# A change to a kernel

A Trainium2 kernel in raw Bass. Each change is traced through the code before it is run; then its result is given, and at the end why.

## The inputs

From the reference program:

~~~python
kernel_name = 'mk_prb_d2_jaxref_r4_4eaf77'
~~~

The reference program's inputs, by name, type and shape:

~~~text
L0_attn_x: float32 [8, 512, 256]
L0_attn_W_qkv: float32 [256, 768]
L0_attn_b_qkv: float32 [768]
L0_ffn_centroids: float32 [8, 256]
L0_ffn_ln_g: float32 [8, 256]
L0_ffn_ln_b: float32 [8, 256]
L0_ffn_w1: float32 [8, 1024, 256]
L0_ffn_b1: float32 [8, 1024]
L0_ffn_w2: float32 [8, 256, 1024]
L0_ffn_b2: float32 [8, 256]
L1_attn_Wqkv_w: float32 [768, 256]
L1_attn_Wqkv_b: float32 [768]
L1_attn_conv_w: float32 [256, 256, 3]
L1_attn_conv_b: float32 [256]
L1_attn_out_w: float32 [256, 256]
L1_attn_out_b: float32 [256]
L1_ffn_U1: float32 [256, 64]
L1_ffn_V1: float32 [64, 1024]
L1_ffn_b1: float32 [1024]
L1_ffn_U2: float32 [1024, 64]
L1_ffn_V2: float32 [64, 256]
L1_ffn_b2: float32 [256]
~~~

## The kernel

This version passes the check below. Parts that the changes do not touch are left out, as marked.

~~~python
import concourse.bass as bass
from concourse import mybir
from contextlib import ExitStack
F32 = mybir.dt.float32
BF = mybir.dt.bfloat16
I32 = mybir.dt.int32
U32 = mybir.dt.uint32
ALU = mybir.AluOpType
ACT = mybir.ActivationFunctionType
AX = mybir.AxisListType
NB = 8
NT = 32
NE = 8
TM = 39
EPS = 1e-5
NEG = -(2.0 ** 127)
DOWN = dict(base=0, pattern=[[-1, 128]], channel_multiplier=1)
QP, KP = (0, 0, 0, 1, 1, 2), (0, 1, 2, 0, 1, 0)
class Waits:
    def __init__(self, engine):
        self.engine = engine
        self.passed = {}
    def wait_ge(self, sem, value):
        if value > self.passed.get(sem.name, 0):
            self.passed[sem.name] = value
            self.engine.wait_ge(sem, value)
class Unit:
    def __init__(self, n, kind, b, c):
        self.n, self.kind, self.b, self.c = n, kind, b, c
        self.causal = kind > 0
        self.buf = n % 3
        self.fill = n // 3 + 1
def layer1_order():
    order, a1, a2 = [], 0, 0
    while a2 < NB:
        if a1 < NB and a1 < a2 + 2:
            order += [(1, a1, 0), (1, a1, 1)]
            a1 += 1
        else:
            order += [(2, a2, 0), (2, a2, 1)]
            a2 += 1
    return order
UNITS0 = [Unit(n, 0, n // 2, n % 2) for n in range(16)]
UNITS1 = [Unit(n, kind, b, c) for n, (kind, b, c) in enumerate(layer1_order(), 16)]
NUM = {(u.kind, u.b, u.c): u.n for u in UNITS0 + UNITS1}
QK = {}
for _u in UNITS0 + UNITS1:
    for _z in ((0, 1) if _u.kind < 2 else (0,)):
        QK[_u.n, _z] = len(QK) + 1
VN = {}
for _u in UNITS0 + UNITS1:
    if _u.kind < 2:
        VN[_u.kind, _u.b, _u.c] = len(VN) + 1
BEFORE_K = {}
_last = None
for _u in UNITS0 + UNITS1:
    if _u.kind < 2:
        BEFORE_K[_u.n], _last = _last, _u
def packs_of(u):
    if u.causal:
        return [(0, (0, 1, 2, 3)), (1, (0, 1)), (1, (2, 3))] + [(qb, (j,)) for j in range(4) for qb in (2, 3)]
    return [(qb, (j,)) for j in range(4) for qb in range(4)]
def s1_uses(u):
    return 2 * (len(packs_of(u)) + 1)
S1_BASE = {}
_n = 0
for _u in UNITS0 + UNITS1:
    S1_BASE[_u.n] = _n
    _n += s1_uses(_u)
LAYER1 = S1_BASE[16]
GROUPS = ((0,), (1, 2, 3), (4, 5, 6, 7))
GROUP = {_b: _i for _i, _g in enumerate(GROUPS) for _b in _g}
def s1_bank(k):
    return k % 2 if k < LAYER1 else (k - LAYER1 + 1) % 3
def exps_of(u, kb):
    return (4, 4, 2, 1)[kb] if u.causal else 4
def exps_before(u, g, kb):
    before = 512 + 22 * (u.n - 16) if u.causal else 32 * u.n
    return before + sum(exps_of(u, k % 4) for k in range(4 * g + kb))
TOPS = {}
_n = 0
for _u in UNITS0:
    for _g in range(2):
        TOPS[_u.n, _g] = _n + len(packs_of(_u))
        _n += len(packs_of(_u)) + 1
for _u in UNITS1:
    for _g in range(2):
# ... lines 88 to 94 stand in the diff
    while any(live):
        for z, (g, every) in enumerate(lanes):
            if live[z] and k % every == 0:
                try:
                    next(g)
                except StopIteration:
                    live[z] = False
        k += 1
def none():
    return iter(())
def steps(n):
    for _ in range(n):
        yield
def weave(e, *lanes):
    if e.counts is None:
        COUNTS.append([sum(1 for _ in g) + 1 for g in lanes])
        return
    counts = e.counts.pop(0)
    order = sorted(((i + 0.5) / n, z) for z, n in enumerate(counts) for i in range(n))
    for _, z in order:
        next(lanes[z], None)
def take(lane, n):
    for _ in range(n):
        if next(lane, 0) == 0:
            return
        yield
def chain(*lanes):
    for lane in lanes:
        yield from lane
def layer0(e):
    u = UNITS0
    weave(e, chain(e.norms(0), e.project_unit(u[0]), e.project_unit(u[1]), e.affinities(0), steps(20)),
          chain(steps(24), e.norms(1), e.affinities(1)), e.bias2())
    e.attention_init()
    weave(e, e.maxp(u[0]), chain(e.norms(2), e.affinities(2)), chain(e.twices(0), e.twices(1), e.twices(2)))
    first, second = e.experts(0), e.experts(1)
    for i in range(16):
        lanes = [e.expp(u[i])]
        if i < 15:
            lanes.append(e.maxp(u[i + 1]))
        if i < 14:
            lanes.append(e.pre0(u[i + 2]))
        if i < NB:
            lanes.append(e.base(i))
        if i == 0:
            lanes += [chain(e.route(), e.scatter()), e.weights(0)]
        if 1 <= i < 8:
            lanes.append(take(first, 34 if i < 7 else 60))
        if i == 8:
            lanes.append(e.weights(1))
        if 9 <= i < 15:
            lanes.append(take(second, 34 if i < 14 else 60))
        weave(e, *lanes)
    e.layer0_end()
def ffn(e):
    e.ffn_begin()
    interleave([(e.gathers(0), 1)])
    interleave([(e.gathers(1), 1), (e.joined(0), 1)])
    e.ffn_parts()
    for b in range(-1, NB - 2):
        lanes = [(e.far(b), 1)] if b >= 0 else []
        if b >= 1:
            lanes.append((e.tail(b - 1), 1))
        lanes.append((e.near(b + 1), 2))
        if b < 1:
            lanes.append((e.gathers(b + 3), 1))
        for z in {-1: (1,), 0: (2, 3)}.get(b, (b + 3,)):
            if z < NB:
                lanes.append((e.joined(z), 1))
        if 0 <= b and b + 4 < NB:
            lanes.append((e.gathers(b + 4), 1))
        if b >= 0:
            lanes.append((e.ones_rows(b), 4))
        if b == NB - 3:
            lanes.append((e.pre1(UNITS1[0]), 1))
        interleave(lanes)
    interleave([(e.far(NB - 2), 1), (e.tail(NB - 3), 1), (e.near(NB - 1), 2), (e.pre1(UNITS1[1]), 1)])
    e.causal_masks()
    interleave([(e.far(NB - 1), 1), (e.tail(NB - 2), 1)])
    last = e.tail(NB - 1)
# ... lines 175 to 186 left out
class Memory:
    def __init__(self, nc, ctx):
# ... lines 189 to 209 left out
        self.MB = [ps("Ma"), ps("Mb"), self.S1[2]]
# ... lines 211 to 229 left out
        self.cT = NM[:, 2048:3076].rearrange("p (c n) -> p c n", c=2)
# ... lines 231 to 248 left out
        self.xTd = nc.dram_tensor("xTd", (NB, 128, 2, 512), F32).ap()
# ... lines 250 to 324 left out
class Signals:
    def __init__(self, nc, ctx):
# ... lines 327 to 331 left out
        self.d_x = [sem(f"d_x{b}") for b in range(NB)]
# ... lines 333 to 381 left out
        self.ct_mm, self.ct_done = sem("ct_mm"), sem("ct_done")
# ... lines 383 to 385 left out
class Engine:
# ... lines 387 to 449 left out
    def base(self, b):
# ... lines 451 to 453 left out
        yield from steps(16)
    def add_norm(self, b, k): pass
    def pre0(self, u):
# ... lines 457 to 459 left out
        yield from self.project_unit(u)
        yield from steps(9)
# ... lines 462 to 473 left out
    def bias2(self):
        return steps(3)
    def route(self):
        self.route_bank = self.bank()
        yield from self.routing()
    def routing(self):
        return steps(46)
    def scatter(self):
        return steps(32)
    def experts(self, p):
        self.experts_begin(p)
        self.fetch(p, 0)
        self.fetch(p, 1)
        yield
        yield from self.lead(p, 0)
        yield from self.rise(p, 0)
        yield from self.lead(p, 1)
        if p == 0:
            self.fetch(p, 2)
        for t in range(TM):
            ahead = t + 3 - p
            if ahead < TM:
                self.fetch(p, ahead)
            self.turn(p, t, self.bank())
            yield
            if t + 1 < TM:
                yield from self.rise(p, t + 1)
            if t + 2 < TM:
                yield from self.lead(p, t + 2)
            i = self.bank()
            for h in range(2):
                self.down(p, t, h, i)
                yield
    def lead(self, p, t):
        if p == 0:
            self.head(t, self.bank())
            yield
    def rise(self, p, t):
        i = self.bank()
        for c in range(2):
            self.up(p, t, c, i)
            yield
    def experts_begin(self, p): pass
    def fetch(self, p, t): pass
    def head(self, t, i): pass
    def up(self, p, t, c, i): pass
    def turn(self, p, t, i): pass
    def down(self, p, t, h, i): pass
    def maxp(self, u):
        return self.maxima(u) if u.causal else self.maxp0(u)
    def maxp0(self, u):
        return steps(s1_uses(u))
    def maxima(self, u):
        for g in range(2):
            for qb, js in packs_of(u):
                self.top(u, g, qb, js)
                next(self.chain, None)
                yield
            self.chain = self.shift(u, g)
        if u.n == 47:
            yield from self.chain
    def shift(self, u, g):
        yield
        yield
        self.turn_m(u, g)
        self.split_m(u, g)
        yield
        self.rows(u, g)
        yield
    def top(self, u, g, qb, js): pass
    def turn_m(self, u, g): pass
    def split_m(self, u, g): pass
    def rows(self, u, g): pass
    def gathers(self, b):
        return steps(4)
    def joined(self, b):
        return steps(18)
    def near(self, b):
        return steps(4)
    def far(self, b):
        return steps(8)
    def tail(self, b):
        return steps(4)
    def ones_rows(self, b):
# ... lines 558 to 606 stand in the diff
    def part(self, u, z, k): pass
    def high1(self, u, z): pass
    def rest(self, u, z): pass
    def fan1(self, u, z): pass
    def values(self, u): pass
    def turn_c(self, u, c): pass
    def keep_c(self, u, c): pass
    def convolve(self, u, i): pass
    def fin1(self, u):
        if u.kind != 2 or u.c != 1:
            return
        yield from steps(6)
        for c in range(2):
            self.turn_f(u, c)
            yield
            self.keep_f(u, c)
            yield
        yield from steps(4)
        for h in range(2):
            self.out(u, h)
            yield
            self.add_out(u, h)
            yield
        self.store(u)
    def turn_f(self, u, c): pass
    def keep_f(self, u, c): pass
    def out(self, u, h): pass
    def add_out(self, u, h): pass
    def store(self, u): pass
    def expp(self, u):
        if u.causal:
            yield from self.exponentials(u)
            return
        for g in range(2):
            for kb in range(4):
                for j0 in range(4):
                    self.scores(u, g, kb, j0, 1, 0)
                    if self.late is not None and j0 >= 1:
                        yield from self.finish()
                    yield
                self.late = (u, g, kb)
        if u.n == 15:
            yield from self.finish()
    def exponentials(self, u):
        for g in range(2):
            for kb in range(4):
                n0 = 128 * kb
                per = (1, 1, 2, 4)[kb]
                for j0 in range(0, 4, per):
                    self.scores(u, g, kb, j0, per, n0)
                    self.products()
                    yield
                self.due.append([2, u, g, kb])
        if u.n == 47:
            for _ in range(8):
                self.products()
                yield
    def products(self):
        for d in self.due:
            d[0] -= 1
        while self.due and self.due[0][0] == 0:
            _, u, g, kb = self.due.pop(0)
            self.product(u, g, kb)
            if kb == 3:
                self.closing = self.close1(u, g)
        next(self.closing, None)
    def close1(self, u, g):
        yield
        self.copy_o(u, g)
        yield
        yield
        self.turn_o(u, g)
        yield
        self.divide(u, g)
        yield
    def copy_o(self, u, g): pass
    def turn_o(self, u, g): pass
    def divide(self, u, g): pass
    def finish(self):
        (u, g, kb), self.late = self.late, None
        self.product(u, g, kb)
        if kb == 3:
            yield
            yield from self.close(u, g)
    def scores(self, u, g, kb, j0, per, n0): pass
    def product(self, u, g, kb): pass
    def close(self, u, g):
        return steps(1)
class TensorE(Engine):
# ... lines 696 to 699 left out
    def mbank(self, i, sem, value):
        if self.mfree[i] is not None:
            self.e.wait_ge(*self.mfree[i])
        self.mfree[i] = (sem, value)
        return self.m.MB[i]
# ... lines 705 to 709 left out
    def turn_x(self, b, c, i):
        e, m, s = self.e, self.m, self.s
        M = self.mbank(i, s.xT_done, 2 * b + c + 1)
# ... lines 713 to 715 left out
    def affinity(self, b, i):
        e, m, s = self.e, self.m, self.s
        M = self.mbank(i, s.af_done, b + 1)
# ... lines 719 to 726 left out
    def project0(self, u, z, i):
# ... lines 728 to 733 left out
        if z < 2:
            M = self.mbank(i, s.rr_done, QK[u.n, z])
            self.query_key(u, z, m.xTb, M)
        else:
            M = self.mbank(i, s.v_done, VN[0, u.b, u.c])
# ... lines 739 to 783 left out
    def s1_free(self, k):
# ... lines 785 to 788 left out
        if k == LAYER1 + 2:
            e.wait_ge(s.qs_done, NB)
# ... lines 791 to 829 left out
    def turn_o(self, u, g):
        e, m, s = self.e, self.m, self.s
        M = self.mbank(1, s.ctx_done, 2 * (u.n - 16) + g + 1)
# ... lines 833 to 836 left out
    def routing(self):
        e, m, s = self.e, self.m, self.s
        yield from steps(8)
        M = self.mbank(self.route_bank, s.counts, 1)
# ... lines 841 to 845 left out
        yield from steps(38)
# ... lines 847 to 850 left out
    def head(self, t, i):
        e, m, s = self.e, self.m, self.s
        self.regs[t] = self.raw.value_load(m.texp[0:1, t:t + 1], min_val=0, max_val=NE - 1)
        M = self.mbank(i, s.hT_done, t + 1)
# ... lines 855 to 859 left out
    def up(self, p, t, c, i):
        e, m, s = self.e, self.m, self.s
        n = p * TM + t
        if c == 0:
            if p:
                self.regs[t] = self.raw.value_load(m.texp[0:1, t:t + 1], min_val=0, max_val=NE - 1)
            self.mbank(i, s.up_done, n + 1)
# ... lines 867 to 870 left out
        z = self.nc.tensor.matmul(m.MB[i][:, :], m.hT[t % 2][:, c, :],
# ... lines 872 to 874 left out
    def turn(self, p, t, i):
        e, m, s = self.e, self.m, self.s
        n = p * TM + t
        M = self.mbank(i, s.turn_done, n + 1)
# ... lines 879 to 883 left out
    def down(self, p, t, h, i):
        e, m, s = self.e, self.m, self.s
        n = p * TM + t
        if h == 0:
            self.mbank(i, s.y_done, n + 1)
            e.wait_ge(s.turn_done, n + 1)
        M = m.MB[i]
# ... lines 891 to 905 left out
        e.wait_ge(s.y_done, 2 * TM)
        e.wait_ge(*self.mfree[2])
    def near(self, b):
        e, m, s = self.e, self.m, self.s
        for c in range(2):
            M = self.mbank(0, s.nT_done, 2 * b + c + 1)
            e.wait_ge(s.xn_done, NB + b + 1)
            self.turn4(M, m.XN[b % 2], c).then_inc(s.nT_mm, 1)
            yield
        M = self.mbank(0, s.p_res, b + 1)
        e.wait_ge(s.nT_done, 2 * b + 2)
        e.wait_ge(s.d_l1, 144)
        for cc in range(2):
            t = self.nc.tensor.matmul(M[:, :], m.U1[:, cc, :], m.XT[:, cc, 512 * b:512 * b + 512],
                                      start=(cc == 0), stop=(cc == 1))
        t.then_inc(s.p_mm, 1)
        yield
        yield
    def far(self, b):
        e, m, s = self.e, self.m, self.s
        p = m.PT[b % 2]
        e.wait_ge(s.p_lo, b + 1)
        e.wait_ge(s.p_dup, b + 1)
        e.wait_ge(s.v1_parts, 1)
        for f in range(8):
            k = 8 * b + f
            if k >= 3:
                e.wait_ge(s.gelu, k - 2)
            for z, (vv, pp) in enumerate(((m.VA, 0), (m.VA, 1), (m.VB, 2))):
                t = self.nc.tensor.matmul(m.hb[k % 3][:, :], vv[:, f * 128:(f + 1) * 128], p[:, pp, :],
                                          start=(z == 0), stop=(z == 2))
            t.then_inc(s.v1_mm, 1)
            if f % 2 == 1 and f >= 3:
                self.second(b, f - 3)
                self.second(b, f - 2)
            yield
    def second(self, b, f):
        e, m, s = self.e, self.m, self.s
        k, h = 8 * b + f, f % 2
        e.wait_ge(s.gelu, k + 1)
        if f < 2 and b >= 2:
            e.wait_ge(s.qs_done, b - 1)
        self.nc.tensor.matmul(m.qb[b % 2][64 * h:64 * h + 64, :], m.U2[:, f, :], m.HT[k % 4],
                              start=(f < 2), stop=(f >= 6), skip_group_check=True).then_inc(s.u2_mm, 1)
    def tail(self, b):
        e, m, s = self.e, self.m, self.s
        self.second(b, 6)
        self.second(b, 7)
        yield
        yield
        for h in range(2):
            M = self.mbank(1, s.y2_add, 2 * b + h + 1)
            e.wait_ge(s.qs_done, b + 1)
            for k in range(2):
                t = self.nc.tensor.matmul(
                    M[:, k * 256:(k + 1) * 256], m.QS[b % 2][:, (2 * h + k) * 128:(2 * h + k + 1) * 128], m.V2,
                    start=True, stop=True)
            t.then_inc(s.y2_mm, 1)
            yield
    def part(self, u, z, k):
        e, m, s, b = self.e, self.m, self.s, u.b
        xT = m.XT[:, :, 512 * b:512 * b + 512]
        i = bank_of(u, z)
        if k == 0:
            e.wait_ge(s.d_l2, 96)
            e.wait_ge(s.nT_done, 2 * b + 2)
            self.mbank(i, *((s.rr_done, QK[u.n, z]) if z < 2 else (s.v_done, VN[1, b, u.c])))
        M = m.MB[i]
        if z < 2:
            off = 256 * z + 128 * u.c
            t = self.nc.tensor.matmul(M[:, :], m.WQ[:, k, off:off + 128], xT[:, k, :], start=(k == 0), stop=(k == 1))
            if k == 1:
                t.then_inc(s.qk_mm, 1)
        else:
            off = 512 + 128 * u.c
            for cc in range(2):
                t = self.nc.tensor.matmul(
                    M[:, k * 128:(k + 1) * 128], xT[:, cc, k * 128:(k + 1) * 128], m.WQ[:, cc, off:off + 128],
                    start=(cc == 0), stop=(cc == 1))
            if k == 3:
# ... lines 986 to 992 stand in the diff
        e, m, s, b, c = self.e, self.m, self.s, u.b, u.c
        if i == 0:
            self.mbank(0, s.rr_done, QK[u.n, 0])
            e.wait_ge(s.ct_done, 2 * b + 2)
            e.wait_ge(s.pads, 1)
        k, cc = i // 2, i % 2
        t = self.nc.tensor.matmul(m.MB[0][:, :], m.CW[:, i, c * 128:c * 128 + 128], m.cT[:, cc, k:k + 512],
                                  start=(i == 0), stop=(i == 5))
        if i == 5:
            t.then_inc(s.qk_mm, 1)
    def layer1_init(self):
        e, s = self.e, self.s
        e.wait_ge(s.gelu, 64)
        e.wait_ge(s.qs_done, NB)
    def turn_f(self, u, c):
        e, m, s, b = self.e, self.m, self.s, u.b
        M = self.mbank(1, s.ft_done, 2 * b + c + 1)
        e.wait_ge(s.ctx_done, 2 * (u.n - 16) + 2)
        self.turn4(M, m.CTX[2], c).then_inc(s.ft_mm, 1)
    def out(self, u, h):
        e, m, s, b = self.e, self.m, self.s, u.b
        M = self.mbank(0, s.out_add, 2 * b + h + 1)
        e.wait_ge(s.ft_done, 2 * b + 2)
        for k in range(2):
            for cc in range(2):
                t = self.nc.tensor.matmul(
                    M[:, k * 256:(k + 1) * 256], m.c2T[:, cc, (2 * h + k) * 128:(2 * h + k + 1) * 128],
                    m.OW[:, cc, :], start=(cc == 0), stop=(cc == 1))
        t.then_inc(s.out_mm, 1)
class VectorE(Engine):
    def begin(self):
        nc, e, m, s = self.nc, self.e, self.m, self.s
        self.own = 0
        self.s1 = 0
        self.rstds = 0
        nc.vector.memset(m.bt, 0.0).then_inc(s.b_zero, 1)
        for ka in m.KA:
            nc.vector.memset(ka[96:99, :, :], 1.0)
        for t in m.V0:
            nc.vector.memset(t[:, :, :, 16:17], 1.0)
        nc.vector.memset(m.PV[:, :], 0.0).then_inc(s.att_ready, 1)
    def mark(self, instruction):
        instruction.then_inc(self.s.v_own, 1)
        self.own += 1
        return self.own
    def moments(self, t):
        m = self.m
        a = self.mark(self.nc.vector.bn_stats(m.sts[:, t, :], m.X[:, t, :]))
        self.e.wait_ge(self.s.v_own, a)
        return self.mark(self.nc.vector.bn_aggr(m.mv[:, t, :], m.sts[:, t, :]))
    def stats(self, b, k):
        self.e.wait_ge(self.s.d_x[b], 16)
        self.last = self.moments(4 * b + k)
    def seed0(self, i, j):
        nc, e, m, s, mark = self.nc, self.e, self.m, self.s, self.mark
        lo, hi = 4 * GROUPS[i][0], 4 * GROUPS[i][-1] + 4
        nu, w, y = m.nu[:, lo:hi], m.nt[:, lo:hi], (m.rs, m.rs2)[j][:, lo:hi]
        if j == 0:
            e.wait_ge(s.v_own, self.last)
            a = mark(nc.vector.tensor_scalar(nu, m.mv[:, lo:hi, 1], EPS, None, ALU.add))
            e.wait_ge(s.v_own, a)
        else:
            e.wait_ge(s.nu0, i + 1)
        a = mark(nc.vector.tensor_scalar(w.bitcast(I32), nu.bitcast(I32), 1, None, ALU.arith_shift_right))
        e.wait_ge(s.v_own, a)
        nc.vector.tensor_scalar(y.bitcast(I32), w.bitcast(I32), -1.0, 1597463007.0,
                                ALU.mult, ALU.add).then_inc(s.seed0[j], 1)
    def normal(self, b, k):
        e, m, s, t = self.e, self.m, self.s, 4 * b + k
        e.wait_ge(s.rstd0[0], GROUP[b] + 1)
        if b >= 2:
            e.wait_ge(s.xT_mm, 2 * b - 2)
        x = self.nc.vector.tensor_scalar(m.xn[b % 2][:, k, :], m.X[:, t, :], m.mv[:, t, 0:1], m.rs[:, t:t + 1],
                                         ALU.subtract, ALU.mult)
        if k == 3:
            x.then_inc(s.xn_done, 1)
    def affinity(self, b, i):
        m, s = self.m, self.s
        self.e.wait_ge(s.af_mm, b + 1)
        self.nc.vector.tensor_copy(m.AF[:, 4 * b:4 * b + 4, :],
                                   m.MB[i][:, 0:32].rearrange("p (k e) -> p k e", k=4)).then_inc(s.af_done, 1)
    def seed(self, var, y, lo, hi, after):
# ... lines 1075 to 1088 left out
        yield from steps(3)
        return n
    def norm(self, b, xn):
# ... lines 1092 to 1096 left out
        n = yield from self.seed(m.mv[:, 4 * b:4 * b + 4, 1], m.rs[:, 4 * b:4 * b + 4], 4 * b, 4 * b + 4, a)
# ... lines 1098 to 1112 left out
    def project0(self, u, z, i):
        m = self.m
        if z < 2:
            self.residue(u, z, m.MB[i], m.BQK[:, 2 * z + u.c:2 * z + u.c + 1])
        else:
            self.value(u, m.MB[i])
# ... lines 1119 to 1155 left out
        M = m.S1[s1_bank(k)]
# ... lines 1157 to 1185 left out
    def divide(self, u, g):
        nc, e, m, s = self.nc, self.e, self.m, self.s
        i = 2 * (u.n - 16) + g
        mo = m.MB[1][:, :].rearrange("p (k j d) -> p k j d", k=4, j=4)
# ... lines 1190 to 1219 left out
    def routing(self):
# ... lines 1221 to 1229 left out
        e.wait_ge(s.af_done, NB)
        e.wait_ge(s.xT_mm, 2 * NB)
        e.wait_ge(s.d_h0, 16 * NB)
# ... lines 1233 to 1256 left out
        a1 = mark(v.tensor_copy(flat(m.wi), m.MB[self.route_bank][:, 0:256]))
        v.tensor_copy(flat(m.tot), m.MB[self.route_bank][:, 256:512]).then_inc(s.counts, 1)
# ... lines 1259 to 1352 left out
    def head(self, t, i):
# ... lines 1354 to 1360 left out
        for c in range(2):
            y = nc.vector.tensor_scalar(
                m.hT[t % 2][:, c, :], m.MB[i][:, c * 128:(c + 1) * 128],
                m.GB[:, bass.ds(r, 1), c:c + 1], m.GB[:, bass.ds(r, 1), 2 + c:3 + c], ALU.mult, ALU.add)
        y.then_inc(s.hT_done, 1)
    def joined(self, b):
# ... lines 1367 to 1381 left out
        yield from self.norm(b, m.XN[b % 2])
    def ffn_parts(self):
# ... lines 1384 to 1403 left out
        v.memset(m.cT[:, :, 0:1], 0.0)
        v.memset(m.cT[:, :, 513:514], 0.0).then_inc(s.pads, 1)
    def near(self, b):
# ... lines 1407 to 1413 left out
        nc.vector.tensor_tensor(m.Pr, m.MB[0][:, :], p[:, 0, :], ALU.subtract).then_inc(s.p_res, 1)
# ... lines 1415 to 1422 left out
    def tail(self, b):
# ... lines 1424 to 1426 left out
        for h in range(2):
            tg = m.X[:, 4 * b + 2 * h:4 * b + 2 * h + 2, :]
            e.wait_ge(s.y2_mm, 2 * b + h + 1)
            e.wait_ge(s.xn_done, NB + b + 1)
            nc.vector.tensor_tensor(tg, tg, m.MB[1][:, :].rearrange("p (k n) -> p k n", k=2),
# ... lines 1432 to 1440 left out
    def layer1_init(self):
        nc, e, m, s = self.nc, self.e, self.m, self.s
        e.wait_ge(s.y2_mm, 2 * NB)
        e.wait_ge(s.qs_done, NB)
        nc.vector.memset(m.KA[0][96:99, :, :], 1.0)
        nc.vector.memset(m.PV[:, :], 0.0).then_inc(s.att_ready, 1)
    def rest(self, u, z):
        m, c = self.m, u.c
        if u.kind == 1:
            self.residue(u, z, m.MB[bank_of(u, z)], m.BQK[:, 2 * z + c:2 * z + c + 1])
        else:
            self.residue(u, z, m.MB[0], m.CB[:, c:c + 1])
    def values(self, u):
        self.value(u, self.m.MB[bank_of(u, 2)])
    def add_out(self, u, h):
# ... lines 1456 to 1459 left out
        nc.vector.tensor_tensor(tg, tg, m.MB[0][:, :].rearrange("p (k n) -> p k n", k=2),
                                ALU.add).then_inc(s.out_add, 1)
class ScalarE(Engine):
    def begin(self):
        self.s2 = 0
    def turn_x(self, b, c, i):
# ... lines 1466 to 1473 left out
        self.nc.scalar.copy(m.xTb[:, c, :], m.MB[i][:, :]).then_inc(s.xT_done, 1)
# ... lines 1475 to 1496 left out
    def project0(self, u, z, i):
        m = self.m
        if z < 2:
            self.high(u, z, m.MB[i], m.BQK[:, 2 * z + u.c:2 * z + u.c + 1])
# ... lines 1501 to 1514 left out
        before = BEFORE_K[u.n] if z else (UNITS0 + UNITS1)[u.n - 1] if u.n else None
# ... lines 1516 to 1521 left out
    def scores(self, u, g, kb, j0, per, n0):
# ... lines 1523 to 1529 left out
        elif u.causal:
            e.wait_ge(s.x2_base, NB)
            e.wait_ge(s.p_mm, NB)
# ... lines 1533 to 1538 left out
    def copy_o(self, u, g):
# ... lines 1540 to 1543 left out
        nc.scalar.copy(m.O[:, :], m.PV[:, :]).then_inc(s.pv_read, 1)
# ... lines 1545 to 1552 left out
    def routing(self):
# ... lines 1554 to 1557 left out
        yield from steps(45)
    def experts_begin(self, p):
        e, s = self.e, self.s
        e.wait_ge(s.tex, 1)
        e.wait_ge(s.d_h0, 16 * NB)
        e.wait_ge(s.d_b1, 16)
        if p == 0:
            self.regs = {}
    def up(self, p, t, c, i):
        e, m, s, n = self.e, self.m, self.s, p * TM + t
        if c == 0:
            return
        self.regs[t] = self.raw.value_load(m.texp[0:1, t:t + 1], min_val=0, max_val=NE - 1)
        e.wait_ge(s.up_mm, n + 1)
        if n >= 2:
            e.wait_ge(s.turn_mm, n - 1)
        self.nc.scalar.copy(m.AA[n % 2], m.MB[i][:, :]).then_inc(s.up_done, 1)
    def turn(self, p, t, i):
        e, m, s, n = self.e, self.m, self.s, p * TM + t
        e.wait_ge(s.turn_mm, n + 1)
        if n:
            e.wait_ge(s.y_mm, n)
        for k in range(4):
            x = self.nc.scalar.activation(
                m.AT[:, k, :], m.MB[i][:, k * 128:(k + 1) * 128], ACT.Relu,
                bias=m.B1T[:, bass.ds(self.regs[t], 1), 4 * p + k:4 * p + k + 1])
        x.then_inc(s.turn_done, 1)
    def down(self, p, t, h, i):
        e, m, s, n = self.e, self.m, self.s, p * TM + t
        if h == 0:
            return
        e.wait_ge(s.y_mm, n + 1)
        if n >= 2:
            sems, before = (s.d_y, n - 2) if n - 2 < TM else (s.d_ya, n - 2 - TM)
            e.wait_ge(sems[before % 2], 16 * (before // 2 + 1))
        self.nc.scalar.copy(m.Y[n % 2], m.MB[i][:, 0:256]).then_inc(s.y_done, 1)
    def ffn_begin(self):
        self.e.wait_ge(self.s.pv_mm, 128)
    def near(self, b):
        nc, e, m, s = self.nc, self.e, self.m, self.s
        p = m.PT[b % 2]
        for c in range(2):
            e.wait_ge(s.nT_mm, 2 * b + c + 1)
            nc.scalar.copy(m.XT[:, c, 512 * b:512 * b + 512], m.MB[0][:, :]).then_inc(s.nT_done, 1)
            yield
        e.wait_ge(s.p_mm, b + 1)
        if b >= 2:
            e.wait_ge(s.v1_mm, 8 * b - 8)
        nc.scalar.copy(p[:, 0, :], m.MB[0][:, :]).then_inc(s.p_hi, 1)
        yield
        yield
        e.wait_ge(s.p_hi, b + 1)
        nc.scalar.copy(p[64:128, 2, :], p[64:128, 0, :]).then_inc(s.p_dup, 1)
    def far(self, b):
        nc, e, m, s = self.nc, self.e, self.m, self.s
        for f in range(8):
            k = 8 * b + f
            e.wait_ge(s.v1_mm, k + 1)
            if k >= 4:
                e.wait_ge(s.u2_mm, k - 3)
            nc.scalar.activation(m.HT[k % 4], m.hb[k % 3][:, :], ACT.Gelu_apprx_tanh,
                                 bias=m.FBI[:, f:f + 1]).then_inc(s.gelu, 1)
            yield
    def tail(self, b):
        e, m, s = self.e, self.m, self.s
        e.wait_ge(s.u2_mm, 8 * b + 8)
        if b >= 2:
            e.wait_ge(s.y2_mm, 2 * b - 2)
        self.nc.scalar.copy(m.QS[b % 2], m.qb[b % 2][:, :]).then_inc(s.qs_done, 1)
        yield from steps(4)
    def high1(self, u, z):
        m, c = self.m, u.c
        self.e.wait_ge(self.s.d_l2, 96)
        if u.kind == 1:
            self.high(u, z, m.MB[bank_of(u, z)], m.BQK[:, 2 * z + c:2 * z + c + 1])
        else:
            self.high(u, z, m.MB[0], m.CB[:, c:c + 1])
    def keep_c(self, u, c):
        e, m, s, b = self.e, self.m, self.s, u.b
        e.wait_ge(s.ct_mm, 2 * b + c + 1)
# ... lines 1638 to 1644 stand in the diff
        if b:
            e.wait_ge(s.out_mm, 2 * b)
        self.nc.scalar.copy(m.c2T[:, c, :], m.MB[1][:, :]).then_inc(s.ft_done, 1)
class GpSimdE(Engine):
    def begin(self):
        g, e, m, s = self.nc.gpsimd, self.e, self.m, self.s
        self.own = 0
        self.rstds = 0
        self.idle = set()
        g.memset(m.ident[:, :], 0.0).then_inc(s.consts, 1)
        e.wait_ge(s.consts, 1)
        g.affine_select(out=m.ident[:, :], in_=m.ident[:, :], compare_op=ALU.not_equal, fill=1.0,
                        **DOWN).then_inc(s.consts, 1)
        for t, pattern, cm in ((m.io8, [[1, NE]], 0), (m.ioT, [[1, TM]], 0), (m.tok, [[128, NT]], 1)):
            g.iota(t[:, :], pattern=pattern, base=0, channel_multiplier=cm,
                   allow_small_or_imprecise_dtypes=True).then_inc(s.consts, 1)
        g.memset(m.z39[:, :], 0).then_inc(s.consts, 1)
        g.iota(m.pid[:, :], pattern=[[0, 1]], base=0, channel_multiplier=1,
               allow_small_or_imprecise_dtypes=True).then_inc(s.consts, 1)
    def mark(self, instruction):
        instruction.then_inc(self.s.g_own, 1)
        self.own += 1
        return self.own
    def iterate(self, y, nu, w, w2):
        g, e, s = self.nc.gpsimd, self.e, self.s
        for i in range(3):
            a = self.mark(g.tensor_tensor(w, y, y, ALU.mult))
            e.wait_ge(s.g_own, a)
            a = self.mark(g.tensor_tensor(w2, w, nu, ALU.mult))
            e.wait_ge(s.g_own, a)
            a = self.mark(g.tensor_scalar(w, w2, -0.5, 1.5, ALU.mult, ALU.add))
            e.wait_ge(s.g_own, a)
            x = g.tensor_tensor(y, y, w, ALU.mult)
            if i < 2:
                e.wait_ge(s.g_own, self.mark(x))
            yield x
    def newton(self, y, lo, hi):
        e, m, s = self.e, self.m, self.s
        yield from steps(3)
        self.rstds += 1
        e.wait_ge(s.seed, self.rstds)
        for i, x in enumerate(self.iterate(y, m.nu[:, lo:hi], m.nt[:, lo:hi], m.nw[:, lo:hi])):
            if i == 2:
                x.then_inc(s.rstd, 1)
            yield
    def newton0(self, i, j):
        g, e, m, s = self.nc.gpsimd, self.e, self.m, self.s
        lo, hi = 4 * GROUPS[i][0], 4 * GROUPS[i][-1] + 4
        nu, w, w2, rs, rs2 = m.nu[:, lo:hi], m.nt[:, lo:hi], m.nw[:, lo:hi], m.rs[:, lo:hi], m.rs2[:, lo:hi]
        e.wait_ge(s.seed0[j], i + 1)
        for x in self.iterate((rs, rs2)[j], nu, w, w2):
            pass
        if j == 0:
            x.then_inc(s.rstd0[0], 1)
            e.wait_ge(s.rstd0[0], i + 1)
            self.mark(g.tensor_scalar(m.rsb[:, lo:hi], rs, 1.0, None, ALU.add))
            a = self.mark(g.tensor_tensor(w, m.mv[:, lo:hi, 0], rs, ALU.mult))
            b = self.mark(g.tensor_tensor(w2, rs, rs, ALU.mult))
            e.wait_ge(s.g_own, a)
            self.mark(g.tensor_scalar(m.bsb[:, lo:hi], w, -1.0, None, ALU.mult))
            e.wait_ge(s.g_own, b)
            a = self.mark(g.tensor_tensor(w2, w2, m.mv[:, lo:hi, 1], ALU.mult))
            e.wait_ge(s.g_own, a)
            g.tensor_scalar(nu, w2, EPS, None, ALU.add).then_inc(s.nu0, 1)
        else:
            e.wait_ge(s.g_own, self.mark(x))
            self.mark(g.tensor_tensor(m.rsa[:, lo:hi], rs, rs2, ALU.mult))
            g.tensor_tensor(m.bsa[:, lo:hi], m.bsb[:, lo:hi], rs2, ALU.mult).then_inc(s.rstd0[1], 1)
    def project0(self, u, z, i):
        if z < 2:
            self.low(u, z)
    def low(self, u, z):
        g, e, m, s = self.nc.gpsimd, self.e, self.m, self.s
        i = QK[u.n, z]
        e.wait_ge(s.rr_done, i)
        g.tensor_copy(m.spl[:, z, 1, :], m.rr[:, :]).then_inc(s.mid_done, 1)
        e.wait_ge(s.mid_done, i)
        g.tensor_tensor(m.spl[:, z, 2, :], m.rr[:, :], m.spl[:, z, 1, :], ALU.subtract).then_inc(s.lo_done, 1)
    def close(self, u, g):
        yield
# ... lines 1725 to 1730 left out
    def routing(self):
        g, e, m, s = self.nc.gpsimd, self.e, self.m, self.s
        e.wait_ge(s.d_h0, 16 * NB)
# ... lines 1734 to 1737 left out
        yield from steps(46)
# ... lines 1739 to 1785 left out
    def causal_masks(self):
        g, e, m, s = self.nc.gpsimd, self.e, self.m, self.s
        e.wait_ge(s.nT_mm, 2 * NB - 2)
# ... lines 1789 to 1796 left out
    def joined(self, b):
        yield from steps(8)
        yield from self.newton(self.m.rs[:, 4 * b:4 * b + 4], 4 * b, 4 * b + 4)
        yield from steps(4)
    def tail(self, b):
        e, m, s = self.e, self.m, self.s
        yield from steps(4)
# ... lines 1804 to 1808 left out
    def rest(self, u, z):
        self.low(u, z)
class SyncE(Engine):
    def begin(self):
# ... lines 1813 to 1818 left out
        for b in range(1, NB):
# ... lines 1820 to 1832 left out
    def load_x(self, b):
        e, m, s = self.e, self.m, self.s
        e.wait_ge(s.d_xT, 16 * (NB - 1))
        e.wait_ge(s.af_mm, NB)
# ... lines 1837 to 1841 left out
    def fan(self, u, z):
# ... lines 1843 to 1856 left out
        for j, part in enumerate(of):
            self.start(to[16 * j:16 * j + 16, :, :], part, s.d_f[z][u.buf])
        if u.kind == 1 and z == 1:
            self.start(m.ks[2 * u.b + u.c], m.spl[:, 1, :, :], s.d_ks)
    def maxp0(self, u):
        for g in range(2):
            yield from steps(len(packs_of(u)))
# ... lines 1864 to 1872 left out
    def scatter(self):
        e, m, s = self.e, self.m, self.s
        yield from steps(32)
# ... lines 1876 to 1906 left out
    def fan1(self, u, z):
        self.fan(u, z)
# ... lines 1909 to 1912 left out
    def end(self):
        self.e.wait_ge(self.s.d_out, 16 * NB)
# ... lines 1915 to 1943 left out
def kernel(**inputs):
    import numpy as np
    import concourse.bacc as bacc
    from concourse.bass_utils import run_bass_kernel_spmd
# ... lines 1948 to 1989 left out
~~~

## The check

Each version is built for the chip and then run in the instruction-level simulator with its race detector on. The run must end, and the outputs must be finite and agree with the reference within bounds. A version can fail by a data race, a semaphore race, a deadlock, NaN or inf, wrong values, a read of memory that it has not written, or a refusal by the build. The simulator fills memory that was never written with NaN and refuses most reads of bytes that still belong to an earlier tile.

## Change 1, to the kernel above

~~~diff
--- before.py
+++ after.py
@@ -88,7 +88,7 @@
         _n += len(packs_of(_u))
         TOPS[_u.n, _g] = _n + 2 * (_u.n - 16) + _g
 def bank_of(u, z):
-    return 2 if u.n < 18 else (0, 1, 0)[z]
+    return 2 if u.n < 18 else (1, 0, 0)[z]
 def interleave(lanes):
     live = [True] * len(lanes)
     k = 0
@@ -558,49 +558,53 @@
         return steps(2 if b < 4 else 0)
     def pre1(self, u):
         if u.kind == 1:
+            self.part(u, 0, 0)
+            yield
+            self.part(u, 0, 1)
+            yield
+            self.high1(u, 0)
+            if u.n >= 18:
+                self.part(u, 1, 0)
+            yield
+            self.rest(u, 0)
+            if u.n < 18:
+                self.part(u, 1, 0)
+            self.part(u, 1, 1)
+            yield
+            self.high1(u, 1)
+            yield
+            self.rest(u, 1)
+            self.fan1(u, 0)
+            yield
+            yield
+            self.fan1(u, 1)
             yield from steps(3)
-            self.part(u, 0, 0)
-            yield
-            self.part(u, 0, 1)
-            yield
-            self.high1(u, 0)
-            yield
-            self.rest(u, 0)
-            self.part(u, 1, 0)
-            yield
-            self.part(u, 1, 1)
-            yield
-            self.fan1(u, 0)
-            self.high1(u, 1)
-            yield
-            self.rest(u, 1)
-            yield
-            yield
-            self.fan1(u, 1)
-            yield
             for k in range(4):
                 self.part(u, 2, k)
                 yield
                 yield
             self.values(u)
             return
-        soon = u.c or u.b not in (0, NB - 1)
-        yield from steps(3 if u.c else 1 if soon else 6)
         if u.c == 0:
-            for c in range(2):
-                self.turn_c(u, c)
-                yield
-                self.keep_c(u, c)
-                yield
+            if u.b in (0, NB - 1):
+                yield from steps(6)
+            self.turn_c(u, 0)
+            yield
+            self.keep_c(u, 0)
+            self.turn_c(u, 1)
+            yield
+            self.keep_c(u, 1)
+            yield
         for i in range(6):
             self.convolve(u, i)
-            if i == 3:
+            if i == 4:
                 self.fan1(u, 1)
-            if soon or i % 2:
+            if u.c or i % 2:
                 yield
         self.high1(u, 0)
         yield
         self.rest(u, 0)
+        yield
         yield
         self.fan1(u, 0)
         yield
@@ -986,7 +990,7 @@
                 t.then_inc(s.v_mm, 1)
     def turn_c(self, u, c):
         e, m, s, b = self.e, self.m, self.s, u.b
-        M = self.mbank(0, s.ct_done, 2 * b + c + 1)
+        M = self.mbank(c, s.ct_done, 2 * b + c + 1)
         e.wait_ge(s.ctx_done, 2 * (NUM[1, b, 1] - 16) + 2)
         self.turn4(M, m.CTX[b % 2], c).then_inc(s.ct_mm, 1)
     def convolve(self, u, i):
@@ -1638,7 +1642,7 @@
         e.wait_ge(s.pads, 1)
         if b:
             e.wait_ge(s.qk_mm, QK[NUM[2, b - 1, 1], 0])
-        self.nc.scalar.copy(m.cT[:, c, 1:513], m.MB[0][:, :]).then_inc(s.ct_done, 1)
+        self.nc.scalar.copy(m.cT[:, c, 1:513], m.MB[c][:, :]).then_inc(s.ct_done, 1)
     def keep_f(self, u, c):
         e, m, s, b = self.e, self.m, self.s, u.b
         e.wait_ge(s.ft_mm, 2 * b + c + 1)
~~~

### Trace

1. Hunks in order.
- `bank_of`: for `u.n >= 18`, z=0 goes from MB[0] to MB[1], z=1 from MB[1] to MB[0], and z=2 stays in MB[0].
- `pre1`, kind 1: no leading steps, `part(u,1,0)` is earlier, both fans are earlier, and `steps(3)` comes before the value parts.
- `pre1`, kind 2: the lead-in remains only for b in (0, 7). `turn_c(1)` shares a segment with `keep_c(0)`, `fan1(u,1)` moves to i == 4, c=0 convolves in pairs, and one yield is added after `rest`.
- `TensorE.turn_c` and `ScalarE.keep_c`: MB[0] becomes MB[c]. The semaphores ct_mm and ct_done keep their counts.

2. Do producer and consumers name the same bank? `part`, `high1`, `rest` and `values` all call `bank_of(u, z)`. `turn_c` takes `self.mbank(c, ...)`, and `keep_c` reads `m.MB[c][:, :]`. Convolutions use MB[0] throughout. They match. A ScalarE PSUM read into SBUF remains legal.

3. Is every reuse of a bank ordered? `mbank` waits on the stored (sem, value) and then stores the new one. Unit 18: z=0 stores (rr_done, QK[18,0]) on bank 1, z=1 stores (rr_done, QK[18,1]) on bank 0, and z=2 on bank 0 first waits on that value. For `turn_c` with b=1, c=0 stores (ct_done, 3) on bank 0 and c=1 stores (ct_done, 4) on bank 1. `convolve` i=0 waits through `mbank(0, ...)` and also has `e.wait_ge(s.ct_done, 2 * b + 2)`, so both halves of cT are present. ct_done is incremented only by ScalarE, whose queue the Trainium skill describes as strict FIFO, so value 3 means c=0. No overwrite is left unordered.

4. Can a bank holder make PE wait for something later in the issue order? This is the deadlock risk, because `turn_o` takes bank 1. Its place follows from `exponentials`: 4+4+2+1 = 11 steps per g. For g=0, kb=3 is step 10; the entry [2, ...] reaches zero at step 12, `copy_o` is at 13, `turn_o` at 15 and `divide` at 16. For g=1, kb=3 is step 21; in the next unit the product is at step 1, `copy_o` at 2, `turn_o` at 4 and `divide` at 5.

5. The layer-1 driver is in left-out lines 175 to 186. The helpers allow two mixes: `weave`, which places step i of n at (i+0.5)/n, or `interleave`, step by step. Both are tried below, with `expp` of one unit beside `pre1` of a later one.

6. Kind 1, n >= 18. Yields: 7 up to the second fan, 3, then 8, so the count is 19. Bank 1 is taken in segment 0 (0.026), filled in segment 1 (0.079), and released by `rest(u,0)` in segment 3 (0.184). `turn_o` is at 4.5/23 = 0.196. By plain steps it is 3 against 4. PE therefore meets `turn_o` after the DVE release in program order, and the k=0 and k=1 parts have no `turn_o` between them. The second `turn_o`, at 0.674, finds bank 1 long free.

7. Bank 0 for the same unit: `part(u,1,0)` in segment 2, `part(u,1,1)` in 3, `rest(u,1)` in 5, z=2 from segment 10 and `values` in 18. Each wait names an earlier item.

8. Kind 2, c=0, b=1..6. Yields: 3+3+1+2+1 = 10, count 11. `turn_c(1)` is at 1.5/11 = 0.136 and `keep_c(1)` at 2.5/11 = 0.227, with `turn_o` at 0.196 between them. Is that a cycle? PE holds at `turn_o` until ct_done reaches 2b+2. ScalarE must reach `keep_c(1)`. Its earlier work is exponentials up to step 4, and in `exponentials` the `scores` call precedes `products`, so PE issued that matmul before `turn_o`. Step 5 is at 0.239, after `keep_c(1)`. ct_mm was already issued at 0.136. The `maxima` chain acts at steps 2, 3, 13 and 14. No cycle appears. By plain steps, `keep_c(1)` is at 2, before 4.

9. b = 0 and b = 7 keep `steps(6)`. Count 17: `turn_c(0)` at 0.382, `turn_c(1)` at 0.441, `keep_c(1)` at 0.5. For b=0 `turn_c` needs ctx_done >= 4, from unit 17's last `divide` at 0.239. For b=7 (n=46) it needs unit 43's last `divide`, at the same place in unit 44. For middle b, such as n=24 needing unit 19 while unit 22 runs, the contexts are older, so dropping the lead-in is harmless.

10. Does `fin1` clash? For a (2,b,1) unit, `turn_f` is at 0.342 and 0.447 with keeps at 0.395 and 0.5, all between bank-1 uses. `out` takes bank 0 at 0.763, while the convolution's `rest` is at 7.5/11 = 0.682. For c=1, convolutions run at 0.045 to 0.5 and `rest` is again at 0.682. The bank is released first.

11. Is cT overwritten too soon? `keep_c` retains `e.wait_ge(s.qk_mm, QK[NUM[2, b - 1, 1], 0])`, covering the last reader of cT.

12. Units 16 and 17 use bank 2 inside `ffn`. Steps: parts at 0 and 1, `high1(0)` at 2, then at step 3 PE waits on rr_done for z=0. DVE's `rest(u,0)` is at step 3. In the same interleave, `tail` matmuls come in lane order before `pre1`, so DVE's y2_mm waits are met by PE work already issued. The third part of `near` falls at k=4 on PE. DVE's yield positions in `near` are left out and not judged. Unit 17's first part waits on v_done of unit 16, whose `values` ended the prior interleave. The last bank-2 user is still the value copy.

13. Earlier parts of unit 16 still wait: `e.wait_ge(s.d_l2, 96)` and `e.wait_ge(s.nT_done, 2 * b + 2)`. The ordering between weight load and read is retained.

14. Fans. `fan1(u,0)` in segment 5 follows `rest(u,0)` in segment 3; `fan1(u,1)` in 7 follows `rest(u,1)` in 5. The destination buffer n % 3 was last used by unit n-3, whose scores ended one expp unit earlier. The waits inside `fan` and `high` are left out, but neither body changed. For kind 2, `fan1(u,1)` reads ks written by the kind-1 unit of the same b, three pairs earlier, or two for b=0 and b=7. DVE work of unit 18 follows `layer1_init` and its y2_mm wait, if that init precedes the unit as its name says.

15. Yield counts: `pre1` is defined once in `Engine`, and no printed subclass overrides it, so the counts collected for `weave` fit every engine.

16. Forecast: a pass. The riskiest access is `turn_c(1)` in bank 1 just before `turn_o`. It is closed for data by `self.mbank(c, s.ct_done, 2 * b + c + 1)`, and against a cycle by `keep_c(1)` at 0.227 coming before the next exponential at 0.239. The remaining doubt is a deadlock from the unseen driver order.

Verdict before the run: it passes the check (chance of passing: 80 in 100).

### Result

The version passed the check. It also gave the right result on a Trainium2 chip.

## Why change 1 passed

A near version deadlocked:

~~~text
DeadlockException: Deadlock detected!
simulate(): machine quiescent with 25 timeline(s) still parked — deadlock:
  core 0 I-19227: parked on SemWait { wait: SyncWait { sync_type: semaphore, id: 151, ant_name: Some("s1_mm"), wait_mode: sem_ge_imm, wait_value: Some(597), wait_reg: None }, receive_overhead_ns: 7 }
  core 0 I-27132: parked on SemWait { wait: SyncWait { sync_type: semaphore, id: 160, ant_name: Some("s2_mm"), wait_mode: sem_ge_imm, wait_value: Some(540), wait_reg: None }, receive_overhead_ns: 8 }
[cut]
~~~

From that version to this one:

~~~diff
--- before.py
+++ after.py
@@ -89,5 +89,5 @@
         TOPS[_u.n, _g] = _n + 2 * (_u.n - 16) + _g
 def bank_of(u, z):
-    return 2 if u.n < 18 else (0, 1, 0)[z]
+    return 2 if u.n < 18 else (1, 0, 0)[z]
 def interleave(lanes):
     live = [True] * len(lanes)
~~~

`turn_o` always takes PSUM bank 1 through `self.mbank(1, ...)`. For g=1 it comes at step 4 of the next unit's `expp`. The projection holding bank 1 must be released by VectorE before that point. The new `return 2 if u.n < 18 else (1, 0, 0)[z]` gives bank 1 to z=0, whose `rest(u, 0)` is in segment 3.

The near version gives bank 1 to z=1. `part(u, 1, 0)` takes it in segment 2, but `rest(u, 1)` comes only in segment 5. TensorE then stops in `turn_o` on z=1's `rr_done`. VectorE needs a later TensorE product first.

The message fits, with the engines likely rather than named. `s2_mm` 540 = 512 + 22 + 6 is unit 17's sixth score matmul, step 5, just behind its first step-4 `turn_o`. `s1_mm` 597 = 544 + 48 + 5 is unit 18's fifth `top`, at step 4 and issued after `turn_o` if the `expp` lane precedes `maxp`. So VectorE is likely parked there, ahead of `rest(u, 1)`. Unit 16 has no step-4 `turn_o`, hence the stop in unit 17. The deciding rule is that each engine takes its waits in program order, together with `mbank`'s wait for the previous holder.

The trace in hindsight. The forecast was right. Step 6 decided it: by plain steps, bank 1 released at 3, `turn_o` at 4; step 4's placement of `turn_o` recounts correctly, and the near version's counts 540 and 597 agree with it. Step 5 assumed the left-out driver mixes `expp` with `pre1` of a later unit; the message supports `expp` of unit 17 beside `maxp` of 18, and likely `pre1` of 19. Steps 9, 10 and 14 leaned on the same pairing, and step 14 also on unprinted `fan` waits and the place of `layer1_init`; step 12 left VectorE's yields in `near` open. The pass settles that no deadlock follows from these for this build. The correct chip run is separate evidence.

To carry over. When a woven schedule moves a projection's start or its PSUM bank, check that VectorE's release of that bank is issued before any VectorE wait on TensorE work queued behind the bank's next user, here `turn_o` on bank 1.
